# Transformer decoder layer with linear self-attention, cross-attention and routed experts

A Trainium2 kernel in raw Bass, and a series of changes to it. Each change is traced through the code, then its result is given.

The kernel runs one decoder layer in phases, each written as a program per engine, and counting semaphores order the engines. Phase 1 pipelines groups of four sequences through a layer norm, the query, key and value projections, a linear attention and a second layer norm, with its products in eight PSUM banks. Phase 2 maps the normalised tokens and the context to exponential features, splits each into three bfloat16 parts and stores them in the DRAM tensors `qparts` and `kparts`. Phase 3 loads those parts into four slots two sequences at a time, forms scores with their maxima as a shift, and attends to the values copied into `vcur`. Phase 4 routes tokens to experts through indirect DMA and gathers the result.

## The inputs

The reference program's inputs, by name, type and shape:

~~~text
x: float32 [32, 128, 128]
ctx_1024: float32 [32, 77, 128]
L0_attn_Wq: float32 [128, 128]
L0_attn_bq: float32 [128]
L0_attn_Wk: float32 [128, 128]
L0_attn_bk: float32 [128]
L0_attn_Wv: float32 [128, 128]
L0_attn_bv: float32 [128]
L0_attn_Wo: float32 [128, 128]
L0_attn_bo: float32 [128]
L0_attn_m: float32 [16]
L0_xattn_fm_w: float32 [8, 8]
L0_xattn_fm_b: float32 [8]
L0_xattn_fc_w: float32 [128, 256]
L0_xattn_fc_b: float32 [128]
L0_ffn_router_w: float32 [16, 128]
L0_ffn_gate_up_proj: float32 [16, 128, 256]
L0_ffn_down_proj: float32 [16, 128, 128]
L0_ffn_shared_gate_w: float32 [512, 128]
L0_ffn_shared_up_w: float32 [512, 128]
L0_ffn_shared_down_w: float32 [128, 512]
~~~

## The kernel

This version passes the check below. Parts that the changes do not touch are left out, as marked.

~~~python
import math
from contextlib import ExitStack
import concourse.bass as bass
from concourse import mybir
ALU = mybir.AluOpType
ACT = mybir.ActivationFunctionType
AX = mybir.AxisListType
F32 = mybir.dt.float32
BF16 = mybir.dt.bfloat16
I32 = mybir.dt.int32
U32 = mybir.dt.uint32
P = 128
HEADS, HD = 16, 8
EX = 2 * HD
HALF = HEADS // 2
LN_EPS, L2_EPS = 1e-5, 1e-12
PARTS = 3
Q_PART = (0, 0, 0, 1, 1, 2)
K_PART = (0, 1, 2, 0, 1, 0)
Q_RUNS = ((0, 0, 3), (3, 1, 2), (5, 2, 1))
K_RUNS = ((0, 0, 3), (3, 0, 2), (5, 0, 1))
ROWS = len(Q_PART) * EX
SHIFT_ROWS = ROWS + PARTS
def decoder_layer(nc, t, out):
    B, S, D = t["x"].shape
    KEYS = t["ctx_1024"].shape[1]
    EXPERTS, _, FF3 = t["expert_w"].shape
    FF = FF3 // 3
    SF = t["shared_gateT"].shape[1]
    CH = SF // P
    TOK = B * S
    JP = 4
    NG = B // JP
    GT = JP * S
    JK = JP * KEYS
    JA = 2
    NA = B // JA
    NBUF = 4
    RING = 8
    TILES = TOK // P + EXPERTS
    SLOTS = TILES * P
    ROW = D + 4
    assert S == D == P and FF == P and HEADS * HD == D and GT == 512
    SCORE_SCALE = float(D) ** -0.5
    UNITS = ((0, 6), (6, 11), (11, 16))
    with ExitStack() as ctx:
        def sb(name, shape, dt=F32):
            return ctx.enter_context(nc.sbuf_tensor(name, shape, dt))
        def arena(name, size):
            start = nc.sbuf_base
            ctx.enter_context(nc.sbuf_tensor(name, [P, size // 4], F32))
# ... lines 52 to 63 left out
        def sem(name):
            return ctx.enter_context(nc.semaphore(name))
        bank = [ctx.enter_context(nc.psum_tensor(f"bank{i}", [P, 512], F32)) for i in range(8)]
        qparts = nc.dram_tensor("qparts", (HEADS, EX, PARTS, TOK), BF16).ap()
        kparts = nc.dram_tensor("kparts", (PARTS, EX, HEADS, B * KEYS), BF16).ap()
        sorted_in = nc.dram_tensor("sorted_in", (SLOTS, ROW), F32).ap()
        routed = nc.dram_tensor("routed", (TOK + SLOTS, D), F32).ap()
# ... lines 71 to 129 left out
        def seqs(tile, g, n=JP):
            return tile[:, bass.ds(g * n, n)]
        def is_first(g):
            return isinstance(g, int) and g == 0
        def wait_on_copy(v, semaphore, value):
            v.wait_ge(semaphore, value)
            v.tensor_copy(carrier[:], eps[:])
        CONSTS = [(ident, "ident"), (headmask, "headmask"), (signs, "signs"), (signcol, "signcol"),
# ... lines 138 to 141 left out
        ROWS_BCAST = [(bqkv[:, 0:D], "L0_attn_bq"), (bqkv[:, D:2 * D], "L0_attn_bk"),
                      (bqkv[:, 2 * D:3 * D], "L0_attn_bv"), (bo[:], "L0_attn_bo"), (fcb[:], "L0_xattn_fc_b")]
        LATE = [(fcw, "fc_wT"), (rw, "router_wT"), (sg, "shared_gateT"), (su, "shared_upT"), (sd, "shared_downT")]
        def ap_of(a):
            return a if isinstance(a, bass.AP) else a[:]
# ... lines 147 to 152 left out
        N_CONST = 16 * (len(CONSTS) + len(ROWS_BCAST))
        def dve_phase0(v):
# ... lines 155 to 157 left out
            v.wait_ge(s["const_in"], N_CONST)
            v.tensor_copy(ident_b[:], ident[:]).then_inc(s["cast"], 1)
            v.tensor_copy(before[:], before_f[:]).then_inc(s["cast"], 1)
            v.tensor_tensor(map_w[:], map_w[:], signs[:], ALU.mult).then_inc(s["map_ready"], 1)
            v.tensor_tensor(map_b[:, 1:2], map_b[:, 0:1], signcol[:], ALU.mult).then_inc(s["map_ready"], 1)
            v.wait_ge(s["esc"], 1)
            v.tensor_scalar(inv_scale[:, 1:2], inv_scale[:, 0:1], 1.0, None, ALU.add).then_inc(s["esc_dve"], 1)
            v.wait_ge(s["esc_dve"], 1)
            v.reciprocal(inv_scale[:, 2:3], inv_scale[:, 1:2]).then_inc(s["esc_dve"], 1)
# ... lines 167 to 171 left out
        def x_seq(g):
            return t["x"][bass.ds(g * JP, JP)].rearrange("b p f -> p b f")
        qkv = [sb(f"qkv{i}", [P, JP, 3 * D]) for i in range(2)]
        ctx_s = [sb(f"ctx{i}", [KEYS, JP, D]) for i in range(2)]
# ... lines 176 to 181 left out
        ln_bias = [sb1(f"ln_bias{k}", [P, JP]) for k in range(2)]
        xnT = [sb1(f"xnT{i}", [P, GT]) for i in range(2)]
        sq = sb1("sq", [P, JP, 2 * D])
        ss = sb1("ss", [P, JP * 2 * HEADS])
        nrm = sb1("nrm", [P, JP * 2 * HEADS])
        rn = sb1("rn", [P, JP * 2 * HEADS])
        qT = sb1("qT", [P, GT])
        mt = sb1("mt", [P, GT])
        mw = sb1("mw", [P, GT])
        xn2 = [sb1(f"xn2_{i}", [P, JP, D]) for i in range(2)]
        def sp_phase1(sp):
            sp.dma_start(seqs(xs, 1), x_seq(1)).then_inc(x_in[1], 16)
            with sp.Fori(1, NG // 2) as g2:
                for par in range(2):
                    sp.wait_ge(x_in[par], g2 * 16)
                    sp.dma_start(seqs(xs, g2 * 2 + par), x_seq(g2 * 2 + par)).then_inc(x_in[par], 16)
        def loop1(eng, step):
            step((0, 0, 0), None, None)
            step((1, 1, 0), (0, 0, 0), None)
            with eng.Fori(0, NG // 2 - 1) as g2:
                step((g2 * 2 + 2, 0, g2 + 1), (g2 * 2 + 1, 1, g2), (g2 * 2, 0, g2))
                step((g2 * 2 + 3, 1, g2 + 1), (g2 * 2 + 2, 0, g2 + 1), (g2 * 2 + 1, 1, g2))
            step(None, (NG - 1, 1, NG // 2 - 1), (NG - 2, 0, NG // 2 - 1))
            step(None, None, (NG - 1, 1, NG // 2 - 1))
        def x_of(g, j):
            return xs[:, bass.ds(g * JP + j, 1)].rearrange("p o f -> p (o f)")
        def dve_phase1(v):
            def statistics(g, k, stat, mean):
                for j in range(JP):
                    i = v.bn_stats(ln_stats[k][:, j], x_of(g, j))
                i.then_inc(s[stat], 1)
                wait_on_copy(v, s[stat], g + 1)
                for j in range(JP):
                    i = v.bn_aggr(ln_mv[k][:, j], ln_stats[k][:, j])
                i.then_inc(s[mean], 1)
            def scale_and_bias(g, k, std_s, rstd_s, bias_s):
                v.wait_ge(s[std_s], g + 1)
                v.reciprocal(ln_rstd[k][:], ln_std[k][:]).then_inc(s[rstd_s], 1)
                v.wait_ge(s[rstd_s], g + 1)
                v.scalar_tensor_tensor(out=ln_bias[k][:], in0=ln_mv[k][:, :, 0], scalar=-1.0, in1=ln_rstd[k][:],
                                       op0=ALU.mult, op1=ALU.mult).then_inc(s[bias_s], 1)
            def step(front, middle, back):
                if front:
                    g, par, g2 = front
                    v.wait_ge(x_in[par], g2 * 16 + 16)
                    statistics(g, 0, "stat1", "mean1")
                if middle:
                    g, par, _ = middle
                    v.wait_ge(s["sq1"], g + 1)
                    v.tensor_reduce(ss[:], sq[:].rearrange("p j (h d) -> p (j h) d", d=HD), AX.X, ALU.add).then_inc(s["ss1"], 1)
                if front:
                    scale_and_bias(front[0], 0, "std1", "rstd1", "bias1")
                if middle:
                    v.wait_ge(s["nrm1"], g + 1)
                    v.tensor_scalar(nrm[:], nrm[:], L2_EPS, None, ALU.max).then_inc(s["nmax1"], 1)
                    v.wait_ge(s["nmax1"], g + 1)
                    v.reciprocal(rn[:], nrm[:]).then_inc(s["rn1"], 1)
                if back:
                    g, par, _ = back
                    v.wait_ge(s["yp"], g + 1)
                    v.wait_ge(s["xb1"], g + 1)
                    x_g = seqs(xs, g).rearrange("p j f -> p (j f)")
                    v.tensor_tensor(x_g, bank[7][:], x_g, ALU.add).then_inc(s["x1"], 1)
                    wait_on_copy(v, s["x1"], g + 1)
                    statistics(g, 1, "stat2", "mean2")
                    scale_and_bias(g, 1, "std2", "rstd2", "bias2")
                if front:
                    g, par, _ = front
                    for j in range(JP):
                        v.wait_ge(s["qkvp"], g * JP + (j + 1))
                        v.tensor_tensor(qkv[par][:, j], bank[1 + j][:, 0:3 * D], bqkv[:], ALU.add).then_inc(s["qkv1"], 1)
                if middle:
                    g, par, _ = middle
                    v.wait_ge(s["kvp"], g + 1)
                    v.scalar_tensor_tensor(out=mt[:].rearrange("p (j f) -> p j f", j=JP),
                                           in0=bank[6][:].rearrange("p (j f) -> p j f", j=JP), scalar=inv_scale[:, 3:4],
                                           in1=headmask[:].rearrange("p (o f) -> p o f", o=1).broadcast_to([P, JP, P]),
                                           op0=ALU.mult, op1=ALU.mult).then_inc(s["mt1"], 1)
            v.wait_ge(s["inv_ready"], 1)
            loop1(v, step)
        def act_phase1(a):
            def deviation(g, k, mean, std_s):
                a.wait_ge(s[mean], g + 1)
                a.activation(ln_std[k][:], ln_mv[k][:, :, 1], ACT.Sqrt, bias=eps[:]).then_inc(s[std_s], 1)
            def normalise(g, k, bias_s, dst, done):
                a.wait_ge(s[bias_s], g + 1)
                for j in range(JP):
                    i = a.activation(dst[:, j], x_of(g, j), ACT.Identity, scale=ln_rstd[k][:, j:j + 1], bias=ln_bias[k][:, j:j + 1])
                i.then_inc(s[done], 1)
            def step(front, middle, back):
                if middle:
                    g, par, _ = middle
                    a.wait_ge(s["qkv1"], g * JP + JP)
                    a.activation(sq[:], qkv[par][:, :, 0:2 * D], ACT.Square).then_inc(s["sq1"], 1)
                if front:
                    deviation(front[0], 0, "mean1", "std1")
                if middle:
                    a.wait_ge(s["ss1"], g + 1)
                    a.activation(nrm[:], ss[:], ACT.Sqrt).then_inc(s["nrm1"], 1)
                if front:
                    g, par, _ = front
                    normalise(g, 0, "bias1", xn[par], "xn1")
                    a.wait_ge(s["xT1p"], g + 1)
                    a.copy(xnT[par][:], bank[0][:]).then_inc(s["xT1"], 1)
                if back:
                    g, par, _ = back
                    deviation(g, 1, "mean2", "std2")
                    normalise(g, 1, "bias2", xn2[par], "xn2")
                if middle:
                    g = middle[0]
                    a.wait_ge(s["qTp"], g + 1)
                    a.copy(qT[:], bank[5][:]).then_inc(s["qT1"], 1)
                if back:
                    g = back[0]
                    a.wait_ge(s["xT2p"], g + 1)
                    a.copy(xT[:, bass.ds(g * GT, GT)], bank[0][:]).then_inc(s["xT2"], 1)
                if middle:
                    g = middle[0]
                    a.wait_ge(s["mwp"], g + 1)
                    a.copy(mw[:], bank[6][:]).then_inc(s["mw1"], 1)
            a.wait_ge(s["set"], 1)
            loop1(a, step)
        def pool_phase1(p):
            def step(front, middle, back):
                if middle:
                    g, par, _ = middle
                    p.wait_ge(s["rn1"], g + 1)
                    for j in range(JP):
                        qk = qkv[par][:, j, 0:2 * D].rearrange("p (h d) -> p h d", d=HD)
                        r = rn[:, j * 2 * HEADS:(j + 1) * 2 * HEADS].rearrange("p (h o) -> p h o", o=1).broadcast_to([P, 2 * HEADS, HD])
                        p.tensor_tensor(qk, qk, r, ALU.mult).then_inc(s["qkn1"], 1)
                if front:
                    g = front[0]
                    p.wait_ge(s["xn1"], g + 1)
                    p.tensor_tensor(seqs(xs, g), seqs(xs, g),
                                    bo[:].rearrange("p (o f) -> p o f", o=1).broadcast_to([P, JP, D]), ALU.add).then_inc(s["xb1"], 1)
            p.wait_ge(s["const_in"], N_CONST)
            loop1(p, step)
        def pe_phase1(pe):
            def step(front, middle, back):
                if back:
                    g = back[0]
                    pe.wait_ge(s["qT1"], g + 1)
                    pe.wait_ge(s["mw1"], g + 1)
                    for j in range(JP):
                        i = pe.matmul(bank[7][:, j * P:(j + 1) * P], qT[:, j * P:(j + 1) * P], mw[:, j * P:(j + 1) * P],
                                      start=True, stop=True)
                    i.then_inc(s["yp"], 1)
                if front:
                    g, par, _ = front
                    pe.wait_ge(s["xn1"], g + 1)
                    for j in range(JP):
                        i = pe.transpose(bank[0][:, j * P:(j + 1) * P], xn[par][:, j], ident[:])
                    i.then_inc(s["xT1p"], 1)
                    pe.wait_ge(s["xT1"], g + 1)
                    for j in range(JP):
                        pe.matmul(bank[1 + j][:, 0:3 * D], xnT[par][:, j * P:(j + 1) * P], wqkv[:],
                                  start=True, stop=True).then_inc(s["qkvp"], 1)
                if middle:
                    g, par, _ = middle
                    for j in range(JP):
                        pe.wait_ge(s["qkn1"], g * JP + (j + 1))
                        i = pe.transpose(bank[5][:, j * P:(j + 1) * P], qkv[par][:, j, 0:D], ident[:])
                        if j == JP - 1:
                            i.then_inc(s["qTp"], 1)
                        i = pe.matmul(bank[6][:, j * P:(j + 1) * P], qkv[par][:, j, 2 * D:3 * D], qkv[par][:, j, D:2 * D],
                                      start=True, stop=True)
                    i.then_inc(s["kvp"], 1)
                if back:
                    g, par, _ = back
                    pe.wait_ge(s["xn2"], g + 1)
                    for j in range(JP):
                        i = pe.transpose(bank[0][:, j * P:(j + 1) * P], xn2[par][:, j], ident[:])
                    i.then_inc(s["xT2p"], 1)
                if middle:
                    g = middle[0]
                    pe.wait_ge(s["mt1"], g + 1)
                    for j in range(JP):
                        i = pe.matmul(bank[6][:, j * P:(j + 1) * P], mt[:, j * P:(j + 1) * P], wo[:], start=True, stop=True)
                    i.then_inc(s["mwp"], 1)
            pe.wait_ge(s["const_in"], N_CONST)
            loop1(pe, step)
        sb2 = early()
        ctxT = sb2("ctxT_s", [P, JK])
        qf = [[qkv[par][:].rearrange("p j f -> p (j f)")[:, hf * GT:(hf + 1) * GT] for hf in range(2)] for par in range(2)]
        kf = [[sb2(f"kf{par}_{hf}", [P, JK])[:] for hf in range(2)] for par in range(2)]
        qpart = [[sb2(f"qpart{par}_{hf}", [P, PARTS, GT], BF16) for hf in range(2)] for par in range(2)]
        kpart = [[sb2(f"kpart{par}_{hf}", [P, PARTS, JK], BF16) for hf in range(2)] for par in range(2)]
        res_q = [sb2(f"res_q{hf}", [P, GT]) for hf in range(2)]
        res_k = [sb2(f"res_k{hf}", [P, JK]) for hf in range(2)]
        def loop2(eng, body):
            for par in range(2):
                body(par, par, 0)
            with eng.Fori(1, NG // 2) as g2:
                for par in range(2):
                    body(g2 * 2 + par, par, g2)
        def sp_phase2(sp, prefetch):
            def ctx_load(g, par):
                sp.dma_start(ctx_s[par][:], t["ctx_1024"][bass.ds(g * JP, JP)].rearrange("b p f -> p b f")).then_inc(c_in[par], 16)
            for par in range(2):
                ctx_load(par, par)
            def body(g, par, g2):
                for hf in range(2):
                    heads = slice(hf * HALF, (hf + 1) * HALF)
                    sp.wait_ge(s["klo"], g * 2 + (hf + 1))
                    for a in range(PARTS):
                        sp.dma_start(kparts[a, :, heads, bass.ds(g * JK, JK)].rearrange("e h t -> h e t"),
                                     kpart[par][hf][:, a]).then_inc(k_sent[par][hf], 16)
                for hf in range(2):
                    heads = slice(hf * HALF, (hf + 1) * HALF)
                    sp.wait_ge(s["qlo"], g * 2 + (hf + 1))
                    sp.dma_start(qparts[heads, :, :, bass.ds(g * GT, GT)].rearrange("h e a t -> (h e) a t"),
                                 qpart[par][hf][:]).then_inc(q_sent[par][hf], 16)
            with sp.Fori(0, NG // 2 - 1) as g2:
                for par in range(2):
                    body(g2 * 2 + par, par, g2)
                    sp.wait_ge(s["ctxTp"], g2 * 2 + (par + 1))
                    ctx_load(g2 * 2 + par + 2, par)
            all_sent(sp, NG // 2 - 1)
            for par in range(2):
                prefetch(par)
                body(NG - 2 + par, par, NG // 2 - 1)
            prefetch(2)
        def all_sent(sp, n):
            for par in range(2):
                for hf in range(2):
                    sp.wait_ge(q_sent[par][hf], n * 16)
                    sp.wait_ge(k_sent[par][hf], n * 16 * PARTS)
        def pe_phase2(pe):
            def body(g, par, g2):
                first = is_first(g)
                pe.wait_ge(c_in[par], g2 * 16 + 16)
                for j in range(JP):
                    i = pe.transpose(bank[0][:, j * KEYS:(j + 1) * KEYS], ctx_s[par][:, j], ident[0:KEYS, 0:KEYS])
                i.then_inc(s["ctxTp"], 1)
                pe.wait_ge(s["ctxT"], g + 1)
                if not first:
                    pe.wait_ge(s["khi"], g * 2)
                for hf in range(2):
                    pe.matmul(bank[1 + hf][:, 0:JK], map_w[:, hf], ctxT[:], start=True, stop=True).then_inc(s["zkp"], 1)
                if not first:
                    pe.wait_ge(s["qhi"], g * 2)
                for hf in range(2):
                    pe.matmul(bank[3 + hf][:], map_w[:, hf], xT[:, bass.ds(g * GT, GT)],
                              start=True, stop=True).then_inc(s["zqp"], 1)
                pe.wait_ge(s["kf"], g * 2 + 2)
                if not first:
                    pe.wait_ge(s["v_ready"], g * 2)
                for hf in range(2):
                    for j in range(JP):
                        i = pe.transpose(bank[5 + j // 2][0:KEYS, (j % 2) * 2 * P + hf * P:(j % 2) * 2 * P + (hf + 1) * P],
                                         kf[par][hf][:, j * KEYS:(j + 1) * KEYS], ident[:])
                i.then_inc(s["vp"], 1)
            pe.wait_ge(s["xT2"], NG)
            loop2(pe, body)
        def act_phase2(a):
            def features(g, par, g2, hf, z, f, part, zp, f_done, hi_done, lo, sent, loads):
                a.wait_ge(s[zp], g * 2 + (hf + 1))
                if not (isinstance(g, int) and g < 2):
                    a.wait_ge(s[lo], g * 2 + (hf - 3))
                a.activation(f, z, ACT.Exp, bias=map_b[:, 1:2]).then_inc(s[f_done], 1)
                if not (isinstance(g, int) and g < 2):
                    a.wait_ge(sent, g2 * (16 * loads))
                a.activation(part[:, 0], z, ACT.Exp, bias=map_b[:, 1:2]).then_inc(s[hi_done], 1)
            def body(g, par, g2):
                a.wait_ge(s["ctxTp"], g + 1)
                a.copy(ctxT[:], bank[0][:, 0:JK]).then_inc(s["ctxT"], 1)
                for hf in range(2):
                    features(g, par, g2, hf, bank[1 + hf][:, 0:JK], kf[par][hf], kpart[par][hf],
                             "zkp", "kf", "khi", "klo", k_sent[par][hf], PARTS)
                for hf in range(2):
                    features(g, par, g2, hf, bank[3 + hf][:], qf[par][hf], qpart[par][hf],
                             "zqp", "qf", "qhi", "qlo", q_sent[par][hf], 1)
                a.wait_ge(s["vp"], g + 1)
                for jj in range(2):
                    a.copy(vals[:, bass.ds(g * JP + 2 * jj, 2), :, 0:EX],
                           bank[5 + jj][0:KEYS].rearrange("p (j h e) -> p j h e", j=2, e=EX)).then_inc(s["v_ready"], 1)
            a.wait_ge(s["map_ready"], 2)
            loop2(a, body)
        def dve_phase2(v):
            def body(g, par, g2):
                if not is_first(g):
                    v.wait_ge(s["qlo"], g * 2)
                for hf in range(2):
                    v.wait_ge(s["qhi"], g * 2 + (hf + 1))
                    v.tensor_tensor(res_q[hf][:], qf[par][hf], qpart[par][hf][:, 0], ALU.subtract).then_inc(s["qres"], 1)
                for hf in range(2):
                    v.wait_ge(s["qres"], g * 2 + (hf + 1))
                    v.tensor_copy(qpart[par][hf][:, 1], res_q[hf][:]).then_inc(s["qmid"], 1)
                for hf in range(2):
                    v.wait_ge(s["qmid"], g * 2 + (hf + 1))
                    v.tensor_tensor(qpart[par][hf][:, 2], res_q[hf][:], qpart[par][hf][:, 1], ALU.subtract).then_inc(s["qlo"], 1)
            loop2(v, body)
        def pool_phase2(p):
            def body(g, par, g2):
                if not is_first(g):
                    p.wait_ge(s["klo"], g * 2)
                for hf in range(2):
                    p.wait_ge(s["khi"], g * 2 + (hf + 1))
                    p.tensor_tensor(res_k[hf][:], kf[par][hf], kpart[par][hf][:, 0], ALU.subtract).then_inc(s["kres"], 1)
                for hf in range(2):
                    p.wait_ge(s["kres"], g * 2 + (hf + 1))
                    p.tensor_tensor(kpart[par][hf][:, 1], res_k[hf][:], eps_p[:].broadcast_to([P, JK]), ALU.add).then_inc(s["kmid"], 1)
                for hf in range(2):
                    p.wait_ge(s["kmid"], g * 2 + (hf + 1))
                    p.tensor_tensor(kpart[par][hf][:, 2], res_k[hf][:], kpart[par][hf][:, 1], ALU.subtract).then_inc(s["klo"], 1)
# ... lines 488 to 508 left out
        LOADS = 16 * (len(Q_PART) + len(K_RUNS))
        def loop3(eng, body, step_a):
            step_a(0, 0, 0)
            step_a(1, 1, 0)
            body(0, 0, 0)
            with eng.Fori(0, NA // NBUF - 1) as g4:
                for r in range(NBUF):
                    body(g4 * NBUF + (r + 1), (r + 1) % NBUF, g4 + (r + 1) // NBUF)
            for g in range(NA - NBUF + 1, NA):
                body(g, g % NBUF, g // NBUF)
        def is_last(g, n=0):
            return isinstance(g, int) and g >= NA - n
        def load_parts(sp, g, r):
            for at, part, n in Q_RUNS:
                for i in range(n):
                    sp.dma_start(qst[r][(at + i) * EX:(at + i + 1) * EX],
                                 qparts[:, :, part, bass.ds(g * JA * S, JA * S)].rearrange("h e t -> e h t")).then_inc(parts_in[r], 16)
            for at, part, n in K_RUNS:
                sp.dma_start(kst[r][at * EX:(at + n) * EX],
                             kparts[part:part + n, :, :, bass.ds(g * JA * KEYS, JA * KEYS)].rearrange("a e h t -> (a e) h t")).then_inc(parts_in[r], 16)
        def sp_phase3(sp):
            all_sent(sp, NG // 2)
            def shift(g, r):
                sp.wait_ge(s["mT"], g + 1)
                for j in range(JA):
                    at = j * (PARTS + 1) * HEADS
                    sp.dma_start(qst[r][ROWS:SHIFT_ROWS, :, j * S:(j + 1) * S], mT[r % 2][at:at + PARTS * HEADS]).then_inc(m_in[r], 16)
            def step_a(g, r, gb):
                if g == 0:
                    shift(g, r)
            def body(g, r, gb):
                if not is_last(g, 3):
                    if not (is_first(g)):
                        sp.wait_ge(s["bp"], g * (4 * JA))
                    load_parts(sp, g + 3, (r + 3) % NBUF)
                if not is_last(g, 1):
                    shift(g + 1, (r + 1) % NBUF)
            loop3(sp, body, step_a)
        def pe_phase3(pe):
            def scores(g, r, j, u):
                h0, h1 = UNITS[u]
                n = j * len(UNITS) + u
                if not (is_first(g) and n < 2):
                    pe.wait_ge(s["amax"], g * (len(UNITS) * JA) + (n - 1))
                for h in range(h0, h1):
# ... lines 554 to 557 left out
            def turn_shift(g):
                if not is_first(g):
                    pe.wait_ge(s["mT"], g)
                pe.wait_ge(s["mlo"], g + 1)
                pe.transpose(bank[5][:, 256:256 + S // 2].bitcast(BF16), mpart[:].rearrange("p j a h -> p (j a h)"),
                             ident_b[:]).then_inc(s["mTp"], 1)
            def step_a(g, r, gb):
                pe.wait_ge(parts_in[r], gb * LOADS + LOADS)
                for j in range(JA):
                    for u in range(len(UNITS)):
                        scores(g, r, j, u)
                if g == 0:
                    turn_shift(g)
            def attend(g, r, j, tails, ahead):
                for u in range(5):
                    if u < 4:
                        n = j * 4 + u
                        if not (is_first(g) and n < 2):
                            pe.wait_ge(s["expd"], g * (4 * JA) + (n - 1))
                        for c in range(4):
                            h = 4 * u + c
                            i = pe.matmul(bank[2 + u % 2][0:KEYS, c * S:(c + 1) * S],
                                          kst[r][0:SHIFT_ROWS, h, j * KEYS:(j + 1) * KEYS],
                                          qst[r][0:SHIFT_ROWS, h, j * S:(j + 1) * S], start=True, stop=True)
                        i.then_inc(s["bp"], 1)
                    ahead(u)
                    if u == 1 and tails:
                        tails[0]()
                    if u > 0:
                        n = j * 4 + u - 1
                        pe.wait_ge(s["expd"], g * (4 * JA) + (n + 1))
                        if u == 1:
                            pe.wait_ge(s["v_cur"], g * JA + (j + 1))
                        if u == 1 and not (is_first(g) and j == 0):
                            pe.wait_ge(s["avs"], g * JA + j)
                        for c in range(4):
                            i = pe.matmul(bank[4][32 * c:32 * c + EX + 1, (u - 1) * P:u * P],
                                          av_lhs(g, r, j, 4 * (u - 1) + c), prob[(u - 1) % 2][:, c],
                                          start=True, stop=True)
                        i.then_inc(s["avp"], 1)
                    if u == 2 and tails:
                        tails[1]()
                    if u == 4 and tails:
                        tails[2]()
            def av_lhs(g, r, j, h):
                return vcur[(r % 2) * JA + j][:, h]
            def tail(g, j):
                def t1():
                    pe.wait_ge(s["avs"], g * JA + (j + 1))
                    for u in range(4):
                        i = pe.transpose(bank[6][:, u * P:(u + 1) * P], avs[:, u * P:(u + 1) * P], ident[:])
                    i.then_inc(s["tavp"], 1)
                def t2():
                    pe.wait_ge(s["avn"], g * JA + (j + 1))
                    for k in range(2):
                        i = pe.transpose(bank[7][:, k * P:(k + 1) * P], avn[:, k * HALF:(k + 1) * HALF].rearrange("p h e -> p (h e)"), ident[:])
                    i.then_inc(s["t2p"], 1)
                def t3():
                    pe.wait_ge(s["t2"], g * JA + (j + 1))
                    for k in range(2):
                        i = pe.matmul(bank[5][:, 0:D], avnT[:, k * P:(k + 1) * P], fcw[:, k], start=(k == 0), stop=(k == 1))
                    i.then_inc(s["fcp"], 1)
                return [t1, t2, t3]
            def body(g, r, gb):
                pe.wait_ge(m_in[r], gb * (16 * JA) + 16 * JA)
                first = is_first(g)
                more = not is_last(g, 2)
                rn_, gn = (r + 2) % NBUF, (gb if r < 2 else gb + 1)
                def ahead(j):
                    def f(u):
                        if j == 0 and u == 0 and more:
                            pe.wait_ge(parts_in[rn_], gn * LOADS + LOADS)
                        if j == 0 and u == 3 and not is_last(g, 1):
                            turn_shift(g + 1)
                        if more and u < len(UNITS):
                            scores(g + 2, rn_, j, u)
                    return f
                attend(g, r, 0, [] if first else tail(g - 1, 1), ahead(0))
                attend(g, r, 1, tail(g, 0), ahead(1))
            pe.wait_ge(s["ones_rows"], 1 + NBUF)
            pe.wait_ge(s["weights_in"], 16 * len(LATE))
            pe.wait_ge(s["v_ready"], 2 * NG)
            loop3(pe, body, step_a)
            for f in tail(NA - 1, 1):
                f()
        def dve_phase3(v):
            def step_a(g, r, gb):
                for n in range(3 * JA):
                    maxima(g, n)
                parts(g)
            def maxima(g, n):
# ... lines 649 to 652 left out
            def parts(g):
                v.wait_ge(s["amax"], g * (3 * JA) + 3 * JA)
                v.tensor_scalar(mx[:], mx[:], -1.0, None, ALU.mult).then_inc(s["neg"], 1)
                v.wait_ge(s["neg"], g + 1)
                v.tensor_copy(mpart[:, :, 0], mx[:]).then_inc(s["mhi"], 1)
# ... lines 658 to 663 left out
            def tail(g, j, stage):
                b = g * JA + j
                if stage == 1:
                    v.wait_ge(s["tavp"], b + 1)
                    av = bank[6][:].rearrange("p (h w) -> p h w", w=32)
                    v.reciprocal(rden[:], av[:, :, EX:EX + 1].rearrange("p h o -> p (h o)")).then_inc(s["rden"], 1)
                    v.wait_ge(s["rden"], b + 1)
                    v.tensor_tensor(avn[:], av[:, :, 0:EX], rden[:].rearrange("p (h o) -> p h o", o=1).broadcast_to([P, HEADS, EX]),
                                    ALU.mult).then_inc(s["avn"], 1)
                if stage == 2:
                    if is_first(g) and j == 0:
                        v.wait_ge(s["xb2"], 1)
                    v.wait_ge(s["fcp"], b + 1)
                    x_b = xs[:, bass.ds(b, 1)].rearrange("p o f -> p (o f)")
                    v.tensor_tensor(x_b, bank[5][:, 0:D], x_b, ALU.add).then_inc(s["x2"], 1)
                    wait_on_copy(v, s["x2"], b + 1)
                    v.bn_stats(stats3[:, bass.ds(b, 1)].rearrange("p o f -> p (o f)"), x_b).then_inc(s["stat3"], 1)
            def body(g, r, gb):
                first = is_first(g)
                more = not is_last(g, 2)
                for j in range(JA):
                    back = None if (first and j == 0) else ((g - 1, 1) if j == 0 else (g, 0))
                    if more:
                        maxima(g + 2, j * 3)
                        maxima(g + 2, j * 3 + 1)
                    if back:
                        tail(*back, 1)
                    if more:
                        maxima(g + 2, j * 3 + 2)
                    v.wait_ge(s["avp"], g * (4 * JA) + (4 * j + 4))
                    v.tensor_copy(avs[:], bank[4][:]).then_inc(s["avs"], 1)
                    if back:
                        tail(*back, 2)
                if more:
                    parts(g + 2)
# ... lines 699 to 702 left out
        def act_phase3(a):
            def copy_shift(g, r):
                a.wait_ge(s["mTp"], g + 1)
                a.copy(mT[r % 2][:], bank[5][:, 256:256 + S // 2].bitcast(BF16)).then_inc(s["mT"], 1)
            def step_a(g, r, gb):
                if g == 0:
                    copy_shift(g, r)
            def body(g, r, gb):
                first = is_first(g)
                for j in range(JA):
                    back = None if (first and j == 0) else (g * JA + j - 1)
                    for u in range(4):
                        n = j * 4 + u
                        a.wait_ge(s["bp"], g * (4 * JA) + (n + 1))
                        if not (first and n < 2):
                            a.wait_ge(s["avp"], g * (4 * JA) + (n - 1))
                        a.activation(prob[u % 2][:].rearrange("p c t -> p (c t)"), bank[2 + u % 2][0:KEYS], ACT.Exp,
                                     scale=SCORE_SCALE).then_inc(s["expd"], 1)
                        if j == 0 and u == 2 and not is_last(g, 1):
                            copy_shift(g + 1, (r + 1) % NBUF)
                        if u == 3 and back is not None:
                            a.wait_ge(s["t2p"], back + 1)
                            a.copy(avnT[:], bank[7][:, 0:2 * P]).then_inc(s["t2"], 1)
            loop3(a, body, step_a)
            a.wait_ge(s["t2p"], B)
            a.copy(avnT[:], bank[7][:, 0:2 * P]).then_inc(s["t2"], 1)
        def pool_phase3(p):
            p.wait_ge(s["v_ready"], 2 * NG)
            def copy_values(b, k):
                p.tensor_copy(vcur[k][:], vals[:, bass.ds(b, 1)].rearrange("p o h e -> p (o h) e")).then_inc(s["v_cur"], 1)
            for b in range(2 * JA):
                copy_values(b, b)
            p.wait_ge(s["xn2"], NG)
            p.tensor_tensor(xs[:], xs[:], fcb[:].rearrange("p (o f) -> p o f", o=1).broadcast_to([P, B, D]),
                            ALU.add).then_inc(s["xb2"], 1)
# ... lines 738 to 742 left out
        N_LG = B * EXPERTS
# ... lines 744 to 782 left out
            def step(i):
                steps[0] += 1
                i.then_inc(s["r_step"], 1)
                v.wait_ge(s["r_step"], steps[0])
# ... lines 787 to 876 left out
            def body(n, r, k):
                if not last_tile(n, 1):
                    mul(n + 1, (r + 1) % RING)
                leave(n, r, k)
# ... lines 881 to 885 left out
        BK_GATE, BK_UP, BK_DOWN = (0, 1), (2, 7), (3, 4)
        BK_LOGITS, BK_LG = (2, 5), 6
        BK_RANK, BK_COUNT = 5, 6
        SCALED = -(-B // (2 * CH - 1))
        def loop_shared(eng, body):
            body(0, 0)
            body(1, 1)
# ... lines 893 to 895 left out
        def last_tile(n, lead):
            return isinstance(n, int) and n >= TILES - lead
        def loop_tiles(eng, body):
            for n in range(RING):
                body(n, n, 0)
# ... lines 901 to 905 left out
        def act_phase4(a):
            a.wait_ge(s["mean3"], 1)
            a.activation(std[:], mv[:, :, 1], ACT.Sqrt, bias=eps[:]).then_inc(s["std3"], 1)
            for i in range(NG + 1):
                if i < NG:
                    a.wait_ge(s["hTp"], i + 1)
                    a.copy(xT[:, i * GT:(i + 1) * GT], bank[i % 2][:]).then_inc(s["hT"], 1)
                if i >= 1:
                    a.wait_ge(s["lgp"], i)
                    if i >= 3:
                        a.wait_ge(s["lgtp"], i - 2)
                    a.copy(lgT[(i - 1) % 2][:], bank[BK_LOGITS[i % 2]][0:EXPERTS]).then_inc(s["lgT"], 1)
            a.wait_ge(s["lg"], 1)
            a.activation(score[:], esc[:], ACT.Exp, scale=-1.0).then_inc(s["escore"], 1)
# ... lines 920 to 933 left out
            def turned(n, r):
                a.wait_ge(s["tTp"], n + 1)
                a.copy(t_hT[r % 2][:], bank[0 + r % 2][:, 0:P]).then_inc(s["tT"], 1)
            def gated(n, r):
                a.wait_ge(s["tgup"], n + 1)
                a.activation(t_sg[r % 2][:], bank[2 + r % 2][:, 0:P], ACT.Silu).then_inc(s["tsilu"], 1)
            def body(n, r, k):
                if not last_tile(n, 2):
                    turned(n + 2, (r + 2) % RING)
                if not last_tile(n, 1):
                    gated(n + 1, (r + 1) % RING)
                if not (isinstance(n, int) and n < 2) and not last_tile(n, RING - 2):
                    load_rows(n + (RING - 2), (r + RING - 2) % RING)
            def load_rows(n, r):
                if not (isinstance(n, int) and n < RING):
                    a.wait_ge(s["ty"], n - (RING - 1))
                a.dma_start(t_row[r][:], sorted_in[bass.ds(n * P, P)]).then_inc(t_in[r], 16)
            a.wait_ge(s["scat"], B * 16)
            for r in range(RING):
# ... lines 953 to 957 left out
        def pool_phase4(p):
# ... lines 959 to 968 left out
            for b in range(B):
                p.indirect_dma_start(out=sorted_in, out_offset=bass.IndirectOffsetOnAxis(ap=pos[:, b:b + 1].bitcast(U32), axis=0),
                                     in_=h_rows[:, b], in_offset=None).then_inc(s["scat"], 16)
            def body(n, r, k):
                if not is_first(n):
                    p.wait_ge(s["carried"], n)
                p.wait_ge(s["ty"], n + 1)
                p.tensor_tensor(carrier_p[:], eps_p[:], eps_p[:], ALU.add).then_inc(s["carried"], 1)
                p.indirect_dma_start(out=routed, out_offset=bass.IndirectOffsetOnAxis(ap=t_no[r][:].bitcast(U32), axis=0),
                                     in_=t_y[r][:], in_offset=None).then_inc(t_out[r], 16)
            loop_tiles(p, body)
        def pe_phase4(pe):
            for i in range(NG + 2):
# ... lines 982 to 988 left out
                if 1 <= i <= NG:
                    pe.wait_ge(s["hT"], i)
                    pe.matmul(bank[BK_LOGITS[i % 2]][0:EXPERTS], rw[:], xT[:, (i - 1) * GT:i * GT], start=True, stop=True).then_inc(s["lgp"], 1)
                if i >= 2:
                    pe.wait_ge(s["lgT"], i - 1)
# ... lines 994 to 1032 left out
            def body(n, r, k):
                if not last_tile(n, 2):
                    turn(n + 2, (r + 2) % RING, k + (r + 2) // RING)
                if not last_tile(n, 1):
                    gate_up(n + 1, (r + 1) % RING)
                pe.wait_ge(s["tact"], n + 1)
                if not (isinstance(n, int) and n < 2):
                    pe.wait_ge(s["ty"], n - 1)
                pe.matmul(bank[4 + r % 2][:, 0:D], t_act[r % 2][:], t_w[r][:, 2 * FF:FF3], start=True, stop=True).then_inc(s["tyd"], 1)
# ... lines 1042 to 1046 left out
        def sp_phase4(sp):
            def load_ring(n0, again):
                expert = [sp.value_load(owner[0:1, bass.ds(n0 + r, 1)], min_val=0, max_val=EXPERTS - 1) for r in range(RING)]
                for r in range(RING):
                    if again:
                        sp.wait_ge(s["tyd"], n0 + (r + 1 - RING))
                    sp.dma_start(t_w[r][:], t["expert_w"][bass.ds(expert[r], 1)].rearrange("o h f -> (o h) f")).then_inc(t_in[r], 16)
            sp.wait_ge(s["etile"], 1)
            load_ring(0, False)
# ... lines 1056 to 1059 left out
            for g in range(NG):
                if g >= 2:
                    sp.wait_ge(s["res_add"], g - 1)
                sp.dma_start(y_back[g % 2][:], routed[g * GT:(g + 1) * GT].rearrange("(j p) f -> p j f", p=P)).then_inc(y_in[g % 2], 16)
                if g >= 1:
                    store(sp, g - 1)
# ... lines 1066 to 1118 left out
def kernel(**inputs):
# ... lines 1120 to 1123 left out
    B, S, D = x.shape
# ... lines 1125 to 1132 left out
    arrays["fm_wT"] = np.tile(fm_w.T, (HEADS, 2 * HALF * 2)).reshape(P, 2, P)
    arrays["fm_b"] = np.tile(np.asarray(inputs["L0_xattn_fm_b"]), HEADS).reshape(P, 1)
# ... lines 1135 to 1150 left out
    arrays["expert_no"] = np.tile(np.arange(experts, dtype=f32), (P, 1))
    arrays["tile_no"] = np.tile(np.arange(tiles, dtype=f32), (P, 1))
# ... lines 1153 to 1156 left out
    for name, a in arrays.items():
        a = np.ascontiguousarray(a)
        feed[f"in_{name}"] = a
        t[name] = nc.dram_tensor(f"in_{name}", a.shape, mybir.dt.from_np(a.dtype), kind="ExternalInput").ap()
    out = nc.dram_tensor("out_x", (B, S, D), F32, kind="ExternalOutput").ap()
# ... lines 1162 to 1165 left out
~~~

## The check

Each version is built for the chip and then run in the instruction-level simulator with its race detector on. The run must end, and the outputs must be finite and agree with the reference within bounds. A version can fail by a data race (a PSUM bank conflict among them), a semaphore race, a deadlock, NaN or inf, wrong values, a read of memory that it has not written, or a refusal by the build. The simulator fills memory that was never written with NaN and refuses most reads of bytes that still belong to an earlier tile.

## Change 1, to the kernel above

~~~diff
--- before.py
+++ after.py
@@ -394,14 +394,13 @@
                                  qpart[par][hf][:]).then_inc(q_sent[par][hf], 16)
             with sp.Fori(0, NG // 2 - 1) as g2:
                 for par in range(2):
-                    body(g2 * 2 + par, par, g2)
                     sp.wait_ge(s["ctxTp"], g2 * 2 + (par + 1))
                     ctx_load(g2 * 2 + par + 2, par)
+                    body(g2 * 2 + par, par, g2)
             all_sent(sp, NG // 2 - 1)
             for par in range(2):
                 prefetch(par)
                 body(NG - 2 + par, par, NG // 2 - 1)
-            prefetch(2)
         def all_sent(sp, n):
             for par in range(2):
                 for hf in range(2):
@@ -527,7 +526,6 @@
                 sp.dma_start(kst[r][at * EX:(at + n) * EX],
                              kparts[part:part + n, :, :, bass.ds(g * JA * KEYS, JA * KEYS)].rearrange("a e h t -> (a e) h t")).then_inc(parts_in[r], 16)
         def sp_phase3(sp):
-            all_sent(sp, NG // 2)
             def shift(g, r):
                 sp.wait_ge(s["mT"], g + 1)
                 for j in range(JA):
@@ -536,6 +534,8 @@
             def step_a(g, r, gb):
                 if g == 0:
                     shift(g, r)
+                    load_parts(sp, 2, 2)
+                    all_sent(sp, NG // 2)
             def body(g, r, gb):
                 if not is_last(g, 3):
                     if not (is_first(g)):
~~~

In sp_phase2 each ctx_load now goes ahead of that step's body, and the third slot's load moves from prefetch(2) to a load_parts call after the first shift, with all_sent behind it. Two things are to be checked: whether load_parts(sp, 2, 2) reads only finished stores to qparts and kparts, and whether s["mT"] reaches 1 without parts_in[2] having been raised.

`load_parts(sp, 2, 2)` reads tokens 512 to 767 of `qparts` (`2 * JA * S` = 512) and the keys of sequences 4 and 5. Phase 2 stores both in step 1, issued in the first trip of `with sp.Fori(0, NG // 2 - 1) as g2:`. `all_sent(sp, NG // 2 - 1)` then waits on each `q_sent` and `k_sent` for every increment issued so far. The Trainium skill, "DMA: Bandwidth & Descriptors", says a full count means landed data, so the load reads finished bytes. The later `all_sent(sp, NG // 2)` precedes group 3's load.

`shift` waits for `s["mT"]` at 1. `copy_shift` raises it after `s["mTp"]`, which `turn_shift(0)` raises after the scores of group 0, whose one wait on a slot's loads is on `parts_in[0]`. PE first asks for `parts_in[2]`, at 144, in `body`, behind `m_in[0]` from that `shift`; SP's nine loads give 9 * 16 = 144.

The moved `ctx_load` waits for PE's transposes of step g. Through ACT these need stores of step g - 3 or earlier, already issued by SP, so no circle forms.

Verdict: it passes the check.

Result: the version passed the check.

## Change 2, on top of change 1

~~~diff
--- before.py
+++ after.py
@@ -196,13 +196,20 @@
                     sp.wait_ge(x_in[par], g2 * 16)
                     sp.dma_start(seqs(xs, g2 * 2 + par), x_seq(g2 * 2 + par)).then_inc(x_in[par], 16)
         def loop1(eng, step):
-            step((0, 0, 0), None, None)
-            step((1, 1, 0), (0, 0, 0), None)
-            with eng.Fori(0, NG // 2 - 1) as g2:
-                step((g2 * 2 + 2, 0, g2 + 1), (g2 * 2 + 1, 1, g2), (g2 * 2, 0, g2))
-                step((g2 * 2 + 3, 1, g2 + 1), (g2 * 2 + 2, 0, g2 + 1), (g2 * 2 + 1, 1, g2))
-            step(None, (NG - 1, 1, NG // 2 - 1), (NG - 2, 0, NG // 2 - 1))
-            step(None, None, (NG - 1, 1, NG // 2 - 1))
+            def group(g2, k):
+                if isinstance(g2, int):
+                    g = g2 * 2 + k
+                    return (g, g % 2, g // 2) if 0 <= g < NG else None
+                return (g2 * 2 + k, k % 2, g2 + k // 2)
+            def at(g2, k):
+                step(group(g2, k + 3), group(g2, k + 2), group(g2, k + 1), group(g2, k))
+            for i in range(-3, 0):
+                at(0, i)
+            with eng.Fori(0, NG // 2 - 2) as g2:
+                at(g2, 0)
+                at(g2, 1)
+            for i in range(NG - 4, NG):
+                at(0, i)
         def x_of(g, j):
             return xs[:, bass.ds(g * JP + j, 1)].rearrange("p o f -> p (o f)")
         def dve_phase1(v):
@@ -220,17 +227,17 @@
                 v.wait_ge(s[rstd_s], g + 1)
                 v.scalar_tensor_tensor(out=ln_bias[k][:], in0=ln_mv[k][:, :, 0], scalar=-1.0, in1=ln_rstd[k][:],
                                        op0=ALU.mult, op1=ALU.mult).then_inc(s[bias_s], 1)
-            def step(front, middle, back):
-                if front:
-                    g, par, g2 = front
+            def step(first, front, middle, back):
+                if first:
+                    g, par, g2 = first
                     v.wait_ge(x_in[par], g2 * 16 + 16)
                     statistics(g, 0, "stat1", "mean1")
                 if middle:
                     g, par, _ = middle
                     v.wait_ge(s["sq1"], g + 1)
                     v.tensor_reduce(ss[:], sq[:].rearrange("p j (h d) -> p (j h) d", d=HD), AX.X, ALU.add).then_inc(s["ss1"], 1)
-                if front:
-                    scale_and_bias(front[0], 0, "std1", "rstd1", "bias1")
+                if first:
+                    scale_and_bias(first[0], 0, "std1", "rstd1", "bias1")
                 if middle:
                     v.wait_ge(s["nrm1"], g + 1)
                     v.tensor_scalar(nrm[:], nrm[:], L2_EPS, None, ALU.max).then_inc(s["nmax1"], 1)
@@ -268,21 +275,23 @@
                 for j in range(JP):
                     i = a.activation(dst[:, j], x_of(g, j), ACT.Identity, scale=ln_rstd[k][:, j:j + 1], bias=ln_bias[k][:, j:j + 1])
                 i.then_inc(s[done], 1)
-            def step(front, middle, back):
+            def step(first, front, middle, back):
+                if front:
+                    g, par, _ = front
+                    a.wait_ge(s["xT1p"], g + 1)
+                    a.copy(xnT[par][:], bank[0][:]).then_inc(s["xT1"], 1)
                 if middle:
                     g, par, _ = middle
                     a.wait_ge(s["qkv1"], g * JP + JP)
                     a.activation(sq[:], qkv[par][:, :, 0:2 * D], ACT.Square).then_inc(s["sq1"], 1)
-                if front:
-                    deviation(front[0], 0, "mean1", "std1")
+                if first:
+                    deviation(first[0], 0, "mean1", "std1")
                 if middle:
                     a.wait_ge(s["ss1"], g + 1)
                     a.activation(nrm[:], ss[:], ACT.Sqrt).then_inc(s["nrm1"], 1)
-                if front:
-                    g, par, _ = front
+                if first:
+                    g, par, _ = first
                     normalise(g, 0, "bias1", xn[par], "xn1")
-                    a.wait_ge(s["xT1p"], g + 1)
-                    a.copy(xnT[par][:], bank[0][:]).then_inc(s["xT1"], 1)
                 if back:
                     g, par, _ = back
                     deviation(g, 1, "mean2", "std2")
@@ -294,7 +303,7 @@
                 if back:
                     g = back[0]
                     a.wait_ge(s["xT2p"], g + 1)
-                    a.copy(xT[:, bass.ds(g * GT, GT)], bank[0][:]).then_inc(s["xT2"], 1)
+                    a.copy(xT[:, bass.ds(g * GT, GT)], bank[7][:]).then_inc(s["xT2"], 1)
                 if middle:
                     g = middle[0]
                     a.wait_ge(s["mwp"], g + 1)
@@ -302,7 +311,7 @@
             a.wait_ge(s["set"], 1)
             loop1(a, step)
         def pool_phase1(p):
-            def step(front, middle, back):
+            def step(first, front, middle, back):
                 if middle:
                     g, par, _ = middle
                     p.wait_ge(s["rn1"], g + 1)
@@ -310,15 +319,15 @@
                         qk = qkv[par][:, j, 0:2 * D].rearrange("p (h d) -> p h d", d=HD)
                         r = rn[:, j * 2 * HEADS:(j + 1) * 2 * HEADS].rearrange("p (h o) -> p h o", o=1).broadcast_to([P, 2 * HEADS, HD])
                         p.tensor_tensor(qk, qk, r, ALU.mult).then_inc(s["qkn1"], 1)
-                if front:
-                    g = front[0]
+                if first:
+                    g = first[0]
                     p.wait_ge(s["xn1"], g + 1)
                     p.tensor_tensor(seqs(xs, g), seqs(xs, g),
                                     bo[:].rearrange("p (o f) -> p o f", o=1).broadcast_to([P, JP, D]), ALU.add).then_inc(s["xb1"], 1)
             p.wait_ge(s["const_in"], N_CONST)
             loop1(p, step)
         def pe_phase1(pe):
-            def step(front, middle, back):
+            def step(first, front, middle, back):
                 if back:
                     g = back[0]
                     pe.wait_ge(s["qT1"], g + 1)
@@ -334,6 +343,8 @@
                         i = pe.transpose(bank[0][:, j * P:(j + 1) * P], xn[par][:, j], ident[:])
                     i.then_inc(s["xT1p"], 1)
                     pe.wait_ge(s["xT1"], g + 1)
+                    if not is_first(g):
+                        pe.wait_ge(s["qkv1"], g * JP)
                     for j in range(JP):
                         pe.matmul(bank[1 + j][:, 0:3 * D], xnT[par][:, j * P:(j + 1) * P], wqkv[:],
                                   start=True, stop=True).then_inc(s["qkvp"], 1)
@@ -351,7 +362,7 @@
                     g, par, _ = back
                     pe.wait_ge(s["xn2"], g + 1)
                     for j in range(JP):
-                        i = pe.transpose(bank[0][:, j * P:(j + 1) * P], xn2[par][:, j], ident[:])
+                        i = pe.transpose(bank[7][:, j * P:(j + 1) * P], xn2[par][:, j], ident[:])
                     i.then_inc(s["xT2p"], 1)
                 if middle:
                     g = middle[0]
~~~

Phase 1 becomes a four-stage pipeline, with the first layer norm one step ahead of its transpose and projections, and the xn2 transposes go to bank[7]. Two things are to be checked: whether every access to bank[7] by the yp matmuls, the s["x1"] add, the xn2 transposes and the xT copy is ordered, and whether every wait in the reordered steps can be met.

In the step with `back` group g, the `yp` matmuls write `bank[7]` and the `s["x1"]` add waits for `s["yp"]`. `statistics(g, 1, "stat2", "mean2")` follows `wait_on_copy(v, s["x1"], g + 1)` and leads to `s["xn2"]`, for which the transposes wait. The `xT` copy waits for `s["xT2p"]`. ACT then issues the `mw` copy of group g + 1, and the next `yp` matmuls wait for `s["mw1"]` at g + 2. The Trainium skill, "PSUM — Partial Sum Buffer", gives ScalarE a strict FIFO queue, so all four accesses are ordered.

In that step `first` is g + 3 and `front` is g + 2. PE's `s["xn1"]` at g + 3 came one step earlier, and its transposes free ACT's opening wait on `s["xT1p"]`. ACT's Square and PE's new wait both need `s["qkv1"]` at 4 * (g + 2), from DVE's preceding step. DVE raises `s["mean1"]` at its head; then `sq1`, `std1`, `ss1`, `bias1`, `nrm1`, `rn1` and `qkn1` each follow from points already passed. The waits behind them keep their former order, so every wait can be met.

Verdict: it passes the check.

Result: the version passed the check.

## Change 3, to the kernel above

~~~diff
--- before.py
+++ after.py
@@ -636,7 +636,6 @@
                 attend(g, r, 1, tail(g, 0), ahead(1))
             pe.wait_ge(s["ones_rows"], 1 + NBUF)
             pe.wait_ge(s["weights_in"], 16 * len(LATE))
-            pe.wait_ge(s["v_ready"], 2 * NG)
             loop3(pe, body, step_a)
             for f in tail(NA - 1, 1):
                 f()
~~~

The change removes the wait on s["v_ready"] that pe_phase3 makes before entering loop3. Two things are to be checked: whether the matmuls in attend read vcur only after copy_values has followed the last copy into vals, and whether the first turn_shift writes bank[5] only after act_phase2 has finished its last read of that bank.

`pool_phase3` opens with `p.wait_ge(s["v_ready"], 2 * NG)`, and `act_phase2` raises that semaphore twice in each of `NG` steps. `copy_values` fills `vcur` behind that wait and raises `s["v_cur"]`. `attend` holds its value matmuls behind `pe.wait_ge(s["v_cur"], g * JA + (j + 1))`, so the path from `vals` to `vcur` holds without PE's own wait.

In its last step ACT waits for `s["vp"]`, then reads `bank[5]` and `bank[6]`, raising `s["v_ready"]` to 2 * NG - 1 and 2 * NG. PE's last wait there in `pe_phase2` is `pe.wait_ge(s["v_ready"], g * 2)` at 2 * NG - 2. `turn_shift(0)` skips `s["mT"]` and writes `bank[5]` from column 256 behind `s["mlo"]` at 1. That comes from DVE, whose last wait on ACT in `dve_phase2` is `s["qhi"]` at 2 * NG; ACT issues that activation before both value copies.

Nothing therefore holds the transpose behind the `bank[5]` copy. The Trainium skill, "PSUM — Partial Sum Buffer", makes a TensorE write beside a ScalarE read of one bank and quadrant a collision: a data race.

Verdict: it fails with a data race.

Result: the version failed with a data race.

~~~text
PsumBankConflict: PSUM bank conflict (core 0): PE WRITE(bank5) and the earlier Activation READ(bank5) both use PSUM bank 5, partitions 0-31, and nothing orders them: the earlier instruction is Activation instruction #217 and engine PE is only synchronized with Activation instructions through #216. Two engines may not access one 2048-byte PSUM bank within the same 32-partition quadrant at the same time, reads included and whether or not their bytes overlap (here partitions 0-76 on Activation and 0-127 on PE): the bank is one single-ported RAM per partition and the hardware does not arbitrate. On trn2 the NEFF runs to completion and NRT reports TRAINIUM_NC_ERROR_TYPE_PSUM_COLLISION (NRT_EXEC_COMPLETED_WITH_ERR, code 1004), a colliding read can return corrupted data and a colliding Activation or DVE write is mostly dropped; measured for every pairing of a PE write, an Activation read or write and a DVE read or write in one block, clean across quadrants and across banks. Order the two with a semaphore wait, or put them on different banks. (neuron-cc's scheduler fences such pairs, in a pass concourse does not run; Tile serializes the accesses to each PSUM bank.)
[cut]
~~~

## Change 4, on top of change 2

~~~diff
--- before.py
+++ after.py
@@ -284,14 +284,16 @@
                     g, par, _ = middle
                     a.wait_ge(s["qkv1"], g * JP + JP)
                     a.activation(sq[:], qkv[par][:, :, 0:2 * D], ACT.Square).then_inc(s["sq1"], 1)
-                if first:
-                    deviation(first[0], 0, "mean1", "std1")
+                if front:
+                    deviation(front[0], 0, "mean1", "std1")
                 if middle:
                     a.wait_ge(s["ss1"], g + 1)
                     a.activation(nrm[:], ss[:], ACT.Sqrt).then_inc(s["nrm1"], 1)
-                if first:
-                    g, par, _ = first
+                if front:
+                    g, par, _ = front
                     normalise(g, 0, "bias1", xn[par], "xn1")
+                    a.wait_ge(s["xT1p"], g + 1)
+                    a.copy(xnT[par][:], bank[0][:]).then_inc(s["xT1"], 1)
                 if back:
                     g, par, _ = back
                     deviation(g, 1, "mean2", "std2")
~~~

In act_phase1, deviation and normalise for the first layer norm move from the first group to the front group, followed by a wait on s["xT1p"] and a copy into xnT. Two things are to be checked: whether s["xn1"] covers a group before act_phase1 first waits for that group's s["xT1p"], and whether s["xT1"] rises exactly once per group.

`at(0, -3)` gives ACT only `first`, group 0, and the changed step does nothing with `first`. In `at(0, -2)` group 0 is `front`, and ACT's step still opens with `a.wait_ge(s["xT1p"], g + 1)`, at 1. `deviation` and `normalise` stand behind it. PE raises `s["xT1p"]` only after transposes held by `pe.wait_ge(s["xn1"], g + 1)`, also at 1, and only `normalise(g, 0, "bias1", xn[par], "xn1")` raises `s["xn1"]`.

The circle closes with both counts at 0: ACT needs PE's transposes, and PE needs the `normalise` queued behind ACT's wait. DVE stops in group 0's `scale_and_bias` on `s["std1"]` at 1, raised by the `deviation` behind that same wait. Pool stops on `s["xn1"]` at 1.

The copy into `xnT` at the head stays, and the diff adds another, so `s["xT1"]` would rise twice per group. Group 0 alone would bring it to 2, the count PE awaits for group 1. That second fault is never reached, because the first copy never starts. The kernel deadlocks.

Verdict: it deadlocks.

Result: the version deadlocked.

~~~text
DeadlockException: Deadlock detected!
simulate(): machine quiescent with 68 timeline(s) still parked — deadlock:
  core 0 I-1494: parked on DeviceAcquire { device: Engine { engine: PE, component: WAIT_STAGE }, role: OTHER, parts: DeviceParts { mask: 65535, mode: 0 } }
  core 0 I-1494: parked on SemWait { wait: SyncWait { sync_type: semaphore, id: 115, ant_name: Some("xn1"), wait_mode: sem_ge_imm, wait_value: Some(1), wait_reg: None }, receive_overhead_ns: 29 }
  core 0 I-1495: parked on DeviceAcquire { device: Engine { engine: PE, component: WAIT_STAGE }, role: OTHER, parts: DeviceParts { mask: 65535, mode: 0 } }
  core 0 I-1496: parked on DeviceAcquire { device: Engine { engine: PE, component: WAIT_STAGE }, role: OTHER, parts: DeviceParts { mask: 65535, mode: 0 } }
[cut]
~~~

## Change 5, on top of change 2

~~~diff
--- before.py
+++ after.py
@@ -303,7 +303,7 @@
                 if back:
                     g = back[0]
                     a.wait_ge(s["xT2p"], g + 1)
-                    a.copy(xT[:, bass.ds(g * GT, GT)], bank[7][:]).then_inc(s["xT2"], 1)
+                    a.copy(xT[:, bass.ds(g * GT, GT)], bank[0][:]).then_inc(s["xT2"], 1)
                 if middle:
                     g = middle[0]
                     a.wait_ge(s["mwp"], g + 1)
@@ -362,7 +362,7 @@
                     g, par, _ = back
                     pe.wait_ge(s["xn2"], g + 1)
                     for j in range(JP):
-                        i = pe.transpose(bank[7][:, j * P:(j + 1) * P], xn2[par][:, j], ident[:])
+                        i = pe.transpose(bank[0][:, j * P:(j + 1) * P], xn2[par][:, j], ident[:])
                     i.then_inc(s["xT2p"], 1)
                 if middle:
                     g = middle[0]
~~~

The xn2 transposes in pe_phase1 and the matching copy into xT in act_phase1 use bank[0] in place of bank[7]. Two things are to be checked: whether the xn2 transposes write bank[0] only after the copy into xnT has read it, and whether the next step's xn transposes write bank[0] only after the copy into xT has read it.

PE's step writes `bank[0]` with the `xn` transposes of `front`, then waits for `s["xT1"]`, raised by ACT's copy into `xnT`. The `xn2` transposes come later in the same step. In the closing steps i = NG - 2 and NG - 1 `front` is None, and the bank's latest reader is the preceding step's copy into `xT`; the `s["mw1"]` wait at the step's head covers it, as the next order shows. The first place holds.

In the step with `back` group g, ACT issues the copy into `xT` behind `s["xT2p"]`, then the `mw` copy of group g + 1. ScalarE's queue is strict FIFO. PE's next step makes `pe.wait_ge(s["mw1"], g + 1)`, there g + 2, before its `xn` transposes, so `bank[0]` has been read. After step NG - 1, `pe.wait_ge(s["xT2"], NG)` guards the context transposes.

`bank[7]` keeps the `yp` matmuls and the `s["x1"]` add. PE's wait on `s["xn2"]` follows that add before the next `yp`.

Verdict: it passes the check.

Result: the version passed the check.
